# A change to a kernel

A Trainium2 kernel in raw Bass. Each change is traced through the code before it is run; then its result is given, and at the end why.

## The inputs

From the reference program:

~~~python
kernel_name = 'mk_decoder_postln_d1_seqx_r4_3ec612'
~~~

The reference program's inputs, by name, type and shape:

~~~text
x: float32 [8, 256, 256]
ctx_1024: float32 [8, 256, 256]
L0_attn_w_qkv: float32 [256, 768]
L0_attn_b_qkv: float32 [768]
L0_attn_w_proj: float32 [256, 256]
L0_attn_b_proj: float32 [256]
L0_xattn_Wq: float32 [256, 256]
L0_xattn_Wk: float32 [256, 256]
L0_xattn_Wv: float32 [256, 256]
L0_xattn_gru_wih: float32 [768, 256]
L0_xattn_gru_whh: float32 [768, 256]
L0_xattn_gru_bih: float32 [768]
L0_xattn_gru_bhh: float32 [768]
L0_xattn_slot_norm_w: float32 [256]
L0_xattn_input_norm_w: float32 [256]
L0_ffn_expert_sel: float32 [16, 256]
L0_ffn_keys: float32 [16, 256, 64]
L0_ffn_values: float32 [16, 64, 256]
L0_ffn_route_scale: float32 [1]
~~~

## The kernel

This version passes the check below. Parts that the changes do not touch are left out, as marked.

~~~python
from contextlib import ExitStack
import concourse.bass as bass
from concourse import mybir
F32, F32R, BF16 = mybir.dt.float32, mybir.dt.float32r, mybir.dt.bfloat16
ALU = mybir.AluOpType
ACT = mybir.ActivationFunctionType
AX = mybir.AxisListType
B, T, D = 8, 256, 256
P = 128
H, DH = 16, 16
NT = T // P
NC = D // P
G3 = 3 * D
NE, EH, TOPK = 16, 64, 4
NH = NE * EH // P
ITERS = 3
PAIRS = B // 2
LN_EPS, RMS_EPS = 1e-5, 1e-6
MASKED = -1e30
HI, LO = 0, 1
PASSES = ((HI, HI), (HI, LO), (LO, HI))
HI_FIRST = ((HI, HI), (LO, HI), (HI, LO))
UNITS = 2 * ITERS
QUADS = 4 * B
LEAD = 4
TAIL = 8
K_ROWS = 2 * 3 * DH
CROSS_LINKS = UNITS * 3 + 2 * 2
EXPERT_LINKS = 2 * 11
EXPERT_LINKS_BEFORE = 9
def due(per, i, k, back=0, step=1):
    return (i * per + (1 - back) * per + k) * step
def pair_of(quad, c):
    return 2 * (quad % 4) + c
def after(engine, signal, count):
    if count > 0:
        engine.wait_ge(signal, count)
def decoder_layer(nc, x, xT, ctx, w_qkv, w_proj, wq, wk, wv, wihT, whhT, eselT, keys, values, cols, lines, out):
    stack = ExitStack()
    with stack:
        def sb(name, shape, dt=F32, where=stack):
            return where.enter_context(nc.sbuf_tensor(name, shape, dt))
        def sem(name):
            return stack.enter_context(nc.semaphore(name))
        events = []
        passed = sem("passed")
        def event(name, per, step=1):
            events.append((sem(name), per * step))
            return events[-1][0]
# ... lines 50 to 131 left out
        q_rows = nc.dram_tensor("q_rows", (B, 8, 48, NC * T), F32, kind="Internal").ap()
        k_rows = nc.dram_tensor("k_rows", (B, 8, 48, NC * T), F32, kind="Internal").ap()
# ... lines 134 to 170 left out
        bank = [stack.enter_context(nc.psum_tensor(f"bank{n}", [P, 512], F32)) for n in range(8)]
        def halves(b):
            return bank[b][:, :].rearrange("p (a n) -> p a n", a=2)
# ... lines 174 to 226 left out
        def next_link():
            links[0] += 1
            return links[0]
        BESIDE = {(0, 0): [("neg", 4, 1), ("k", 2, 2)], (0, 1): [("k", 2, 3)], (1, 1): [("yT", 2, -1)],
# ... lines 231 to 235 left out
        BOUNDS = {"neg": (0, 16), "k": (2, 8), "q": (2, 8), "v": (1, 8), "yT": (0, 8), "y": (0, 8), "pr": (0, 8), "x1T": (0, 8)}
        QUADS_AND_TAIL = range(-LEAD, QUADS + TAIL)
# ... lines 238 to 245 left out
        BESIDE_BANK, BESIDE_FREE = {}, {}
# ... lines 247 to 257 left out
        def context(j):
            cT, kT, *vg = ((0, 1, 3, 2, 0), (1, 3, 2, 4, 5))[j]
            jobs = [(("cT", j), cT, cT_lo, 2, 2 + j + 1), (("kT", j), kT, kT_lo, 2, 2 + j + 1)]
            return jobs + [(("vg", 3 * j + g), vg[g], vg_lo, 6, 6 + 3 * j + g + 1) for g in range(3)]
        def front(u):
            return [(("ss", u), 0, ms_ok, UNITS, u + 1), (("sc", u), 3, sc_ok, UNITS, u + 1), (("rb", u), 1, rb_ok, UNITS, u + 1)]
        def mid(u):
            return [(("r", u), 4, r_ok, UNITS, u + 1), (("z", u), 5, zt_ok, UNITS, u + 1), (("hn", u), 6, g_ok, UNITS, u + 1),
                    (("tt", u), 2, tt_ok, UNITS, u + 1)]
        def back(u):
            return [(("xn", u), 7, np_ok, UNITS, u + 1)]
# ... lines 269 to 277 left out
        FIRST_BANK = {("cT", 0): (0, max_ok, 3 * QUADS), ("kT", 0): (1, max_ok, 3 * QUADS),
# ... lines 279 to 284 left out
        def context_bank(key, first):
            return FIRST_BANK[key][0] if first else BANK2[key]
        EXPERT_ORDER = [("gb", 0), ("gb", 1), ("gT", 1), ("h", 4), ("gb", 2), ("h", 5), ("gb", 3), ("h", 6),
# ... lines 288 to 290 left out
        AHEAD = (("tT", 0), ("tT", 1), ("lg", 0), ("lT", 0), ("lg", 1), ("gT", 0), ("lT", 1), ("h", 0), ("h", 1), ("h", 2), ("h", 3))
        FIRST_TEXT = (1, 3)
        LAST_TEXT = (0, 2)
# ... lines 294 to 305 left out
        def split3(pe, dst, left, right, first, last):
            for n, (a, b) in enumerate(PASSES):
                mm = pe.matmul(dst, left(a), right(b), start=first and n == 0, stop=last and n == 2,
                               skip_group_check=True)
            return mm
        def transpose4(pe, b, src):
            for c in range(2):
                for t in range(2):
                    mm = pe.transpose(halves(b)[:, c, t * P:(t + 1) * P], src(t, c), ident[:, :])
            return mm
        VG_ROWS = (((0, 2, 0),), ((0, 1, 0), (1, 1, 1)), ((0, 2, 1),))
        def f32(ap):
            return ap.bitcast(F32)
# ... lines 319 to 321 left out
            def rows(w, n):
                return w.rearrange("(c p) n -> p c n", p=P)
            def load_x(n):
                after(sp, u1_ok, n - 1)
                sp.dma_start(x_in[:, n % 2, :, :], x[n, :, :].rearrange("(t p) d -> p t d", p=P)).then_inc(x_arr[n % 2], 16)
            def load_xT(pair):
                after(sp, xT_lo, 2 * pair)
                sp.dma_start(xT_in[:, :, :], rows(xT[pair, :, :], NC)).then_inc(xT_arr, 16)
            def rows_of(mem, n):
                return mem[n, :, :, :].rearrange("s (a d) w -> s d a w", a=3)
# ... lines 332 to 356 left out
            def maxima(hh):
                n, half = hh // 2, hh % 2
                sp.wait_ge(neg_ok, hh + 1)
                for e in range(2):
                    sp.dma_start(f32(q_op[K_ROWS:K_ROWS + 1, n % 2, e, 4 * half:4 * half + 4, :]),
                                 f32(negT[4 * e:4 * e + 4, hh % 2, :])).then_inc(neg_in[hh % 2], 16)
# ... lines 363 to 465 left out
            def rstd(i, var, ev, std, k, slot):
                pool.wait_ge(var, due(2, i, k))
                pool.tensor_tensor(std[:, 1, :], std[:, 0, :], half_neg[:, :], ALU.pow).then_inc(ev, 1)
            def text_lo(piece):
                pool.wait_ge(xT_hi, piece + 1)
                pool.tensor_tensor(xT_hl[:, LO, piece % 2, :], xT_in[:, piece % 2, :], f32(xT_hl[:, HI, piece % 2, :]),
                                   ALU.subtract).then_inc(xT_lo, 1)
            def residual(n):
                pool.wait_ge(x_arr[n % 2], 16 * (n // 2 + 1))
                for t in range(NT):
                    r = pool.tensor_tensor(x_in[:, n % 2, t, :], x_in[:, n % 2, t, :], bp_row[:, :], ALU.add)
                r.then_inc(xr_ok, 1)
            def causal(tile, quad, third):
                pool.wait_ge(exp_ok, 3 * quad + third + 1)
                pool.affine_select(out=tile, in_=tile, compare_op=ALU.is_ge, fill=0.0, base=0,
                                   pattern=[[0, 4], [1, P]], channel_multiplier=-1).then_inc(sel_ok, 1)
            def inverse_std(n):
                pool.wait_ge(var1, n + 1)
                pool.tensor_tensor(std1[:, n % 2, 1, :], std1[:, n % 2, 0, :], half_neg[:, :], ALU.pow).then_inc(rstd1, 1)
            def context_scale(r):
                for j in range(2):
                    pool.wait_ge(c_mean, due(2, r, 2 + j + 1))
                    pool.tensor_tensor(c_rs[:, j, :], c_ms[:, j, :], half_neg[:, :], ALU.pow).then_inc(c_rstd, 1)
            def next_slots_lo(i, j):
                pool.wait_ge(sl_hi, due(6, i, 6 + j + 1))
                pool.wait_ge(sl_ok, due(8, i, 8 + j + 1))
                pool.tensor_tensor(slots_hl[:, j, LO, :, :], slots[:, j, :, :],
                                   f32(slots_hl[:, j, HI, :, :]), ALU.subtract).then_inc(sl_lo, 1)
            def slot_norm(i, u):
                j = u % 2
                pool.wait_ge(ms_ok, due(UNITS, i, u + 1))
                pool.tensor_tensor(s_rs[:, j, :], s_ms[:, j, :], half_neg[:, :], ALU.pow).then_inc(rs_ok, 1)
# ... lines 498 to 541 left out
                def attn_lo(u):
                    j = u % 2
                    pool.wait_ge(at_hi, due(UNITS, i, u + 1))
                    pool.tensor_tensor(attn_hl[:, j, LO, :, :], attn[:, j, :, :],
                                                    f32(attn_hl[:, j, HI, :, :]), ALU.subtract).then_inc(at_lo, 1)
# ... lines 547 to 586 left out
        def _(act):
            def copy(dst, src, **kw):
                return act.activation(dst, src, ACT.Copy, **kw)
            act.wait_ge(consts, 1)
            copy(warm[:, :], mean_col[:, :])
            def text_hi(piece):
                pair, c = divmod(piece, 2)
                act.wait_ge(xT_arr, 16 * (pair + 1))
                after(act, v_mm, 2 * pair)
                copy(xT_hl[:, HI, c, :], xT_in[:, c, :]).then_inc(xT_hi, 1)
            def operand_hi(n, mm, hl, bias, hi, b):
                pair, c = divmod(n, 2)
                act.wait_ge(mm, n + 1)
                for batch in range(2):
                    after(act, rows_out[batch], 16 * 6 * pair)
                act.activation(hl[:, HI, :, c, :], halves(b), ACT.Identity, bias=bias).then_inc(hi, 1)
            def queries_hi(n, b):
                operand_hi(n, q_mm, q_hl, bq_col[:, n % 2:n % 2 + 1], q_hi, b)
            def keys_hi(n, b):
                operand_hi(n, k_mm, k_hl, bq_col[:, NC + n % 2:NC + n % 2 + 1], k_hi, b)
            def maxima_out(hh):
                act.wait_ge(neg_mm, hh + 1)
                after(act, neg_in[hh % 2], 32 * (hh // 2))
                copy(negT[:, hh % 2, :], bank[BESIDE_BANK["neg", hh, 0]][0:8, 0:T]).then_inc(neg_ok, 1)
            def exps(quad, third):
                act.wait_ge(t_mm, 3 * quad + third + 1)
                after(act, pv_mm, quad - 2)
                dst = pT1[:, quad % 3, :, :] if third == 2 else pT0[:, quad % 3, 2 * third:2 * third + 2, :]
                act.activation(dst, bank[2 + (3 * quad + third) % 2][:, :].rearrange("p (h n) -> p h n", h=4 if third == 2 else 2),
                               ACT.Exp).then_inc(exp_ok, 1)
            def heads_out(n, half):
                act.wait_ge(pv_mm, 4 * n + 2 * half + 2)
                after(act, yT_mm, 2 * n)
                copy(a_sb[:, half, :], bank[4 + half][:, :]).then_inc(a_ok, 1)
            def heads_hi(n):
                act.wait_ge(y_mm, n + 1)
                after(act, pr_mm, n)
                copy(y_hl[:, HI, :, :], halves(BESIDE_BANK["y", n, 0])).then_inc(y_hi, 1)
            def text_out(n):
                act.wait_ge(x1T_mm, n + 1)
                copy(x1T[:, :, n * T:(n + 1) * T], halves(BESIDE_BANK["x1T", n, 0])).then_inc(x1T_ok, 1)
            def context_squares(r, j):
                act.wait_ge(c_arr[j], due(1, r, 2, step=16))
                for t in range(NT):
                    ins = act.activation(junk[:, j, t, :], c_in[:, j, t, :], ACT.Square, accum_out=c_ss[:, j, t:t + 1])
                ins.then_inc(c_sq, 1)
            def context_text_hi(r, j, first=False):
                act.wait_ge(cT_mm, due(2, r, 2 + j + 1))
                act.wait_ge(vg_mm, due(6, r, 6 + 3 * j))
                copy(cT_hl[:, HI, :, :], halves(context_bank(("cT", j), first))).then_inc(cT_hi, 1)
            def context_keys_hi(r, j, first=False):
                act.wait_ge(kT_mm, due(2, r, 2 + j + 1))
                src = halves(context_bank(("kT", j), first))
                for c in range(NC):
                    ins = act.activation(kT_hl[:, j, HI, c, :], src[:, c, :], ACT.Identity, scale=slot_col[:, c:c + 1])
                ins.then_inc(kT_hi, 1)
# ... lines 643 to 650 left out
            def context_hi(r, j):
                context_keys_hi(r, j)
                for g in range(3):
                    context_values_hi(r, j, g)
            def first_slots_hi(j):
                copy(slots_hl[:, j, HI, :, :], x1T[:, :, j * T:(j + 1) * T]).then_inc(sl_hi, 1)
# ... lines 657 to 724 left out
                    elif key == (1, 0) and 0 <= 2 * period - 1 < B:
                        heads_out(2 * period - 1, 1)
                    elif key == (2, 2) and 0 <= 2 * period - 1 < B:
                        heads_hi(2 * period - 1)
                    elif key == (3, 0) and 0 <= 2 * period < B:
                        heads_out(2 * period, 0)
                    elif key == (3, 1) and 0 <= 2 * period - 2 < B:
                        text_out(2 * period - 2)
                    elif key == (4, 2) and 1 <= period + 2 < PAIRS:
                        text_hi(2 * (period + 2))
                    elif key == (5, 0) and 0 <= 2 * period < B:
                        heads_out(2 * period, 1)
                    elif key == (5, 1) and 1 <= period + 2 < PAIRS:
                        text_hi(2 * (period + 2) + 1)
                    elif key == (6, 1) and 2 <= 2 * period + 4 < B:
                        queries_hi(2 * period + 4, BESIDE_BANK["q", 2 * period + 4, 0])
                    elif key == (6, 2) and 0 <= 2 * period < B:
                        heads_hi(2 * period)
                    elif key == (7, 0) and 0 <= 2 * period + 1 < B:
                        heads_out(2 * period + 1, 0)
                    elif key == (7, 1):
                        if 0 <= 2 * period - 1 < B:
                            text_out(2 * period - 1)
                        if 2 <= 2 * period + 5 < B:
                            queries_hi(2 * period + 5, BESIDE_BANK["q", 2 * period + 5, 0])
                    if 0 <= quad < QUADS:
                        exps(quad, third)
                first_context(quad)
            act.drain().then_inc(done[1], 1)
            act.wait_ge(done[1], 4)
            def expert_text_hi(i, j, b):
                act.wait_ge(tT_mm, due(2, i, j + 1))
                act.wait_ge(h_mm, due(8, i, 4 * j + 4, back=1))
                copy(x2T_hl[:, j, HI, :, :], halves(b)).then_inc(tT_hi, 1)
            def cross(i, last=False):
                def next_slots_hi(j):
                    act.wait_ge(hn_mm, due(UNITS, i, 5 + j))
                    copy(slots_hl[:, j, HI, :, :], x1T[:, :, bass.ds((i + 1) * (2 * T) + j * T, T)]).then_inc(sl_hi, 1)
                def start(u):
                    j = u % 2
                    act.wait_ge(sl_ok, due(8, i, u + 1 if u < UNITS else 8 + 1))
                    act.wait_ge(ss_mm, due(UNITS, i, u))
                    act.activation(sq[:, :, :], slots[:, j, :, :], ACT.Square).then_inc(sq_ok, 1)
                def scale(u):
                    act.wait_ge(rb_mm, due(UNITS, i, u + 1))
                    copy(rs_bc[:, u % 2, :], bank[1][:, 0:T]).then_inc(rb_ok, 1)
                def soft(u):
                    j = u % 2
                    act.wait_ge(smax_ok, due(UNITS, i, u + 1))
                    for t in range(NT):
                        r = act.activation(attn[:, j, t, :], attn[:, j, t, :], ACT.Exp, bias=s_max[:, j, t:t + 1],
                                           accum_out=s_sum[:, j, t:t + 1])
                    r.then_inc(e_ok, 1)
                def attn_hi(u):
                    j = u % 2
                    act.wait_ge(at_ok, due(UNITS, i, u + 1))
                    copy(attn_hl[:, j, HI, :, :], attn[:, j, :, :]).then_inc(at_hi, 1)
                def reset_gate(u):
                    act.wait_ge(r_mm, due(UNITS, i, u + 1))
                    for c in range(NC):
                        r = act.activation(gate_r[:, c, :], halves(4)[:, c, :], ACT.Tanh, scale=0.5, bias=brz_col[:, c:c + 1])
                    r.then_inc(r_ok, 1)
                def gates(u):
                    act.wait_ge(np_ok, due(UNITS, i, u + 1))
                    for c in range(NC):
                        r = act.activation(cand[:, c, :], gate_r[:, c, :], ACT.Tanh, bias=bih_col[:, 2 * NC + c:2 * NC + c + 1])
                    r.then_inc(n_ok, 1)
                    act.wait_ge(z_mm, due(UNITS, i, u + 1))
                    for c in range(NC):
                        r = act.activation(gate_z[:, c, :], halves(5)[:, c, :], ACT.Tanh, scale=0.5, bias=brz_col[:, NC + c:NC + c + 1])
                    r.then_inc(zt_ok, 1)
                def slots_hi(u):
                    j = u % 2
                    if u < UNITS - 2:
                        act.wait_ge(sl_ok, due(8, i, 2 + u + 1))
                        copy(slots_hl[:, j, HI, :, :], slots[:, j, :, :]).then_inc(sl_hi, 1)
                scale(0)
                soft(0)
                start(1)
                attn_hi(0)
                for u in range(UNITS):
                    if u + 1 < UNITS:
                        scale(u + 1)
                    reset_gate(u)
                    if u + 1 < UNITS:
                        soft(u + 1)
                    gates(u)
                    if u + 2 < UNITS:
                        start(u + 2)
                    slots_hi(u)
                    if u == 3 and not last:
                        context_squares(i, 0)
                        context_squares(i, 1)
                    if last and u < 4:
                        part, staged = ((keys_hl, st_keys), (values_hl, st_values))[u // 2]
                        half = slice(u % 2 * (NC if u < 2 else NH) // 2, (u % 2 + 1) * (NC if u < 2 else NH) // 2)
                        act.wait_ge(ffn_in, 32)
                        act.wait_ge(consts, 26)
                        copy(part[:, HI, half, :], staged[:, half, :]).then_inc(ffn_hi, 1)
                    if u == 4 and not last:
                        context_text_hi(i, 0)
                    if u + 1 < UNITS:
                        attn_hi(u + 1)
                    if u == 4 and not last:
                        context_hi(i, 0)
                        context_text_hi(i, 1)
                    if u == 4 and last:
                        act.wait_ge(ffn_lo, 4)
                        expert_text_hi(0, 0, FIRST_TEXT[0])
                        expert_text_hi(0, 1, FIRST_TEXT[1])
                if not last:
                    next_slots_hi(0)
                    start(UNITS)
                    context_hi(i, 1)
                    next_slots_hi(1)
            with act.Fori(0, PAIRS - 1) as i:
                cross(i)
            cross(PAIRS - 1, last=True)
            def text(i, j, first=False):
                if first:
                    act.wait_ge(uT_mm, due(2, PAIRS - 1, 2))
                else:
                    act.wait_ge(x2_ok, due(2, PAIRS - 1, 2))
                act.wait_ge(tT_mm, due(2, i, j + 1, back=1))
                copy(x2f[:, j, :, :], x2[:, bass.ds(i * (2 * NT) + j * NT, NT), :]).then_inc(xf_ok, 1)
            def exp_logits(i, j, b):
                act.wait_ge(lT_mm, due(2, i, j + 1))
                if j:
                    act.wait_ge(gt_ok, due(2, i, 1))
                else:
                    act.wait_ge(gt_ok, due(2, i, 2, back=1))
                act.activation(prb[:, :, 0:NE], bank[b][:, 0:NT * NE].rearrange("p (t e) -> p t e", t=NT),
                               ACT.Exp, scale=-1.0).then_inc(lx_ok, 1)
            def gates_hi(i, j, b):
                act.wait_ge(gT_mm, due(2, i, j + 1))
                act.wait_ge(gb_mm, due(8, i, 4 * j + 4, back=1))
                copy(gateT_hl[0:NE, j, :], bank[b][0:NE, 0:T]).then_inc(gT_hi, 1)
            def relu(i, n):
                act.wait_ge(h_mm, due(8, i, n + 1))
                if n >= 4:
                    act.wait_ge(h_lo, due(8, i, n - 3))
                else:
                    act.wait_ge(h_lo, due(8, i, 8 + n - 3, back=1))
                act.activation(hid[:, n % 4, :, :], halves(4 + n % 2), ACT.Relu).then_inc(h_relu, 1)
            def experts(i, last, first=False):
                def hidden_hi(n):
                    j, g = n // 4, n % 4
                    act.wait_ge(h_ok, due(8, i, n + 1))
                    act.wait_ge(o_mm, due(2, i, j + 1, back=1))
                    copy(hid_hl[:, j, HI, 2 * g:2 * g + 2, :], hid[:, g, :, :]).then_inc(h_hi, 1)
                if first:
                    hidden_hi(0)
                    exp_logits(0, 1, 1)
                else:
                    gates_hi(i, 1, 1)
                    hidden_hi(0)
                relu(i, 4)
                hidden_hi(1)
                if not last:
                    text(i + 1, 0, first)
                relu(i, 5)
                hidden_hi(2)
                if not last:
                    text(i + 1, 1, first)
                relu(i, 6)
                if first:
                    gates_hi(0, 1, 1)
                hidden_hi(3)
                relu(i, 7)
                if not last:
                    expert_text_hi(i + 1, 0, 0)
                hidden_hi(4)
                hidden_hi(5)
                hidden_hi(6)
                hidden_hi(7)
                if not last:
                    expert_text_hi(i + 1, 1, 1)
                    exp_logits(i + 1, 0, 0)
                    gates_hi(i + 1, 0, 0)
                    exp_logits(i + 1, 1, 1)
                    for n in range(4):
                        relu(i + 1, n)
            relu(0, 0)
            exp_logits(0, 0, FIRST_TEXT[0])
            for n in range(1, 4):
                relu(0, n)
            gates_hi(0, 0, FIRST_TEXT[0])
            experts(0, False, True)
            with act.Fori(1, PAIRS - 1) as i:
                experts(i, False)
            experts(PAIRS - 1, True)
        @block.vector
        def _(dve):
            def sub_hi(dst, src, hi):
                return dve.tensor_tensor(dst, src, f32(hi), ALU.subtract)
            prep = [0]
            def step(ins):
                ins.then_inc(prep_dve, 1)
                prep[0] += 1
                dve.wait_ge(prep_dve, prep[0])
            def text_lo(piece):
                dve.wait_ge(xT_hi, piece + 1)
                sub_hi(xT_hl[:, LO, piece % 2, :], xT_in[:, piece % 2, :], xT_hl[:, HI, piece % 2, :]).then_inc(xT_lo, 1)
            def operand_lo(n, hl, bias, hi, lo, b):
                dve.wait_ge(hi, n + 1)
                dve.scalar_tensor_tensor(hl[:, LO, :, n % 2, :], halves(b), bias, f32(hl[:, HI, :, n % 2, :]),
                                         ALU.add, ALU.subtract).then_inc(lo, 1)
            def queries_lo(n, b):
                operand_lo(n, q_hl, bq_col[:, n % 2:n % 2 + 1], q_hi, q_lo, b)
            def keys_lo(n, b):
                operand_lo(n, k_hl, bq_col[:, NC + n % 2:NC + n % 2 + 1], k_hi, k_lo, b)
            def values_out(n, b):
                dve.wait_ge(v_mm, n + 1)
                after(dve, pv_mm, 4 * (n - 2))
                for t in range(NT):
                    r = dve.tensor_tensor(v_aug[:, n % 3, t, :, 0:DH], halves(b)[:, t, :].rearrange("p (h d) -> p h d", d=DH),
                                          bv_row[:, :].rearrange("p (h d) -> p h d", d=DH), ALU.add)
                r.then_inc(v_ok, 1)
            def maxima(quad, third):
                hh, s2 = quad // 2, quad % 2
                fill = 3 * quad + third
                dve.wait_ge(n_mm, fill + 1)
                after(dve, neg_mm, hh - 1)
                if third == 0:
                    dst = neg_max[:, hh % 2, 0, :].rearrange("p (e s c) -> p s c e", s=2, c=2)[:, s2, :, :]
                    src = bank[fill % 2][:, :].rearrange("p (c e n) -> p c e n", c=2, e=2)
                else:
                    dst = neg_max[:, hh % 2, 1, :].rearrange("p (e s c) -> p s c e", s=2, c=2)[:, s2, third - 1, :]
                    src = halves(fill % 2)
                dve.tensor_reduce(dst, src, AX.X, ALU.max, negate=True).then_inc(max_ok, 1)
            def inverse_sums(n):
                dve.wait_ge(yT_mm, 2 * n + 2)
                after(dve, yn_ok, 2 * n)
                for qt in range(NT):
                    r = dve.reciprocal(inv[:, qt, :].unsqueeze(2),
                                       bank[BESIDE_BANK["yT", n, qt]][:, :].rearrange("p (h w) -> p h w", w=2 * DH)[:, :, DH:DH + 1])
                r.then_inc(inv_ok, 1)
            def heads(n, qt):
                dve.wait_ge(inv_ok, n + 1)
                after(dve, y_mm, n)
                dve.tensor_tensor(y_nat[:, qt, :].rearrange("p (h d) -> p h d", d=DH),
                                  bank[BESIDE_BANK["yT", n, qt]][:, :].rearrange("p (h w) -> p h w", w=2 * DH)[:, :, 0:DH],
                                  inv[:, qt, :].unsqueeze(2).to_broadcast([P, H, DH]), ALU.mult).then_inc(yn_ok, 1)
            def heads_lo(n):
                dve.wait_ge(y_hi, n + 1)
                sub_hi(y_hl[:, LO, :, :], halves(BESIDE_BANK["y", n, 0]), y_hl[:, HI, :, :]).then_inc(y_lo, 1)
            def residual(n):
                dve.wait_ge(pr_mm, n + 1)
                dve.wait_ge(xr_ok, n + 1)
                after(dve, x1T_mm, n - 1)
                dve.tensor_tensor(u1[:, n % 2, :, :], halves(BESIDE_BANK["pr", n, 0]), x_in[:, n % 2, :, :], ALU.add).then_inc(u1_ok, 1)
            def variance(n):
                dve.wait_ge(u1_ok, n + 1)
                for t in range(NT):
                    ins = dve.bn_stats(stats1[:, t, :], u1[:, n % 2, t, :])
                ins.then_inc(ln1, 1)
                dve.wait_ge(ln1, 2 * n + 1)
                for t in range(NT):
                    ins = dve.bn_aggr(mv1[:, n % 2, t, :], stats1[:, t, :])
                ins.then_inc(ln1, 1)
                dve.wait_ge(ln1, 2 * n + 2)
                dve.tensor_scalar(std1[:, n % 2, 0, :], mv1[:, n % 2, :, 1], LN_EPS, None, ALU.add).then_inc(var1, 1)
            def norm(n):
                dve.wait_ge(rstd1, n + 1)
                for t in range(NT):
                    ins = dve.tensor_scalar(u1[:, n % 2, t, :], u1[:, n % 2, t, :], mv1[:, n % 2, t, 0:1], std1[:, n % 2, 1, t:t + 1],
                                            ALU.subtract, ALU.mult)
                ins.then_inc(x1_ok, 1)
            def context_mean(r):
                for j in range(2):
                    dve.wait_ge(c_sq, due(2, r, 2 + j + 1))
                    dve.tensor_scalar(c_ms[:, j, :], c_ss[:, j, :], 1.0 / D, RMS_EPS, ALU.mult, ALU.add).then_inc(c_mean, 1)
            def context_text_lo(r, j, first=False):
                dve.wait_ge(cT_hi, due(2, r, 2 + j + 1))
                sub_hi(cT_hl[:, LO, :, :], halves(context_bank(("cT", j), first)), cT_hl[:, HI, :, :]).then_inc(cT_lo, 1)
            def context_keys_lo(r, j, first=False):
                dve.wait_ge(kT_hi, due(2, r, 2 + j + 1))
                src = halves(context_bank(("kT", j), first))
                for c in range(NC):
                    ins = dve.scalar_tensor_tensor(kT_hl[:, j, LO, c, :], src[:, c, :], slot_col[:, c:c + 1],
                                                   f32(kT_hl[:, j, HI, c, :]), ALU.mult, ALU.subtract)
                ins.then_inc(kT_lo, 1)
            def context_values_lo(r, j, g, first=False):
                dve.wait_ge(vg_hi, due(6, r, 6 + 3 * j + g + 1))
                src = halves(context_bank(("vg", 3 * j + g), first))
                for row, size, t in VG_ROWS[g]:
                    rows = slice(2 * g + row, 2 * g + row + size)
                    ins = dve.scalar_tensor_tensor(vg_hl[:, j, LO, rows, :], src[:, row:row + size, :], c_rs[:, j, t:t + 1],
                                                   f32(vg_hl[:, j, HI, rows, :]), ALU.mult, ALU.subtract)
                ins.then_inc(vg_lo, 1)
            def context_lo(r, j):
                context_keys_lo(r, j)
                for g in range(3):
                    context_values_lo(r, j, g)
            def first_slots(j):
                dve.wait_ge(x1T_ok, j + 1)
                dve.wait_ge(t_mm, 3 * (QUADS - 4))
                dve.tensor_copy(slots[:, j, :, :], x1T[:, :, j * T:(j + 1) * T]).then_inc(sl_ok, 1)
            def first_context(quad):
                if quad == QUADS - 5:
                    context_mean(-1)
                elif quad == QUADS - 4:
                    context_text_lo(-1, 0, True)
                    first_slots(0)
                elif quad == QUADS - 3:
                    context_keys_lo(-1, 0, True)
                    first_slots(1)
                elif quad == QUADS - 2:
                    context_values_lo(-1, 0, 0, True)
                elif quad == QUADS - 1:
                    context_values_lo(-1, 0, 1, True)
                elif quad == QUADS:
                    context_values_lo(-1, 0, 2, True)
                    context_text_lo(-1, 1, True)
                elif quad == QUADS + 1:
                    context_keys_lo(-1, 1, True)
                    dve.wait_ge(ss_mm, due(UNITS, -1, UNITS + 1))
                    dve.tensor_scalar(s_ms[:, 0, :], bank[FIRST_BANK["ss", UNITS][0]][:, 0:NT], RMS_EPS, None, ALU.add).then_inc(ms_ok, 1)
                elif quad == QUADS + 2:
                    context_values_lo(-1, 1, 0, True)
                    dve.tensor_copy(c_now[:, :, :], c_rs[:, :, :]).then_inc(c_kept, 1)
                elif quad == QUADS + 3:
# ... lines 1047 to 1139 left out
            def layer_norm(i, chain, per, src, stats, mv, std, var, rstd, k, result, ok):
                moments(i, chain, per, src, stats, mv, std, var)
                normal(i, src, mv, std, rstd, k, result, ok)
            def normal(i, src, mv, std, rstd, k, result, ok):
                dve.wait_ge(rstd, due(2, i, k))
                for t in range(NT):
                    ins = dve.tensor_scalar(result(t), src(t), mv[:, t, 0:1], std[:, 1, t:t + 1], ALU.subtract, ALU.mult)
                ins.then_inc(ok, 1)
            def expert_text_lo(i, j, b):
                dve.wait_ge(tT_hi, due(2, i, j + 1))
                sub_hi(x2T_hl[:, j, LO, :, :], halves(b), x2T_hl[:, j, HI, :, :]).then_inc(tT_lo, 1)
            def logits(i, j, b):
                dve.wait_ge(lg_mm, due(2, i, j + 1))
                dve.tensor_copy(logT[:, j, :], bank[b][0:NE, 0:T]).then_inc(lg_ok, 1)
            def route(i, r, j):
                def linked():
                    dve.wait_ge(expert_chain, i * EXPERT_LINKS + next_link())
                dve.wait_ge(lx_ok, due(2, r, j + 1))
                dve.tensor_scalar(prb[:, :, 0:NE], prb[:, :, 0:NE], 1.0, None, ALU.add).then_inc(expert_chain, 1)
                linked()
                dve.reciprocal(prb[:, :, 0:NE], prb[:, :, 0:NE]).then_inc(expert_chain, 1)
                linked()
                dve.sem_inc(passed, 1)
                for t in range(NT):
                    ins = dve.max(top8[:, t, :], prb[:, t, 0:NE])
                ins.then_inc(expert_chain, 1)
                linked()
                dve.memset(top8[:, :, TOPK:], -1.0).then_inc(expert_chain, 1)
                linked()
                dve.sem_inc(passed, 1)
                for t in range(NT):
                    ins = dve.match_replace(prbx[:, t, :], top8[:, t, :], prb[:, t, :], 0.0)
                ins.then_inc(expert_chain, 1)
                linked()
                dve.wait_ge(gT_mm, due(2, r, 1) if j else due(2, r, 2, back=1))
                dve.tensor_tensor(gate[:, :, :], prb[:, :, 0:NE], prbx[:, :, 0:NE], ALU.subtract).then_inc(expert_chain, 1)
                linked()
                dve.tensor_reduce(gsum[:, :], gate[:, :, :], AX.X, ALU.add).then_inc(expert_chain, 1)
                linked()
                dve.tensor_scalar(gsum[:, :], gsum[:, :], 1e-9, None, ALU.max).then_inc(expert_chain, 1)
                linked()
                dve.reciprocal(ginv[:, :], gsum[:, :]).then_inc(expert_chain, 1)
                linked()
                for t in range(NT):
                    ins = dve.tensor_scalar(gate[:, t, :], gate[:, t, :], ginv[:, t:t + 1], route_col[:, 0:1], ALU.mult, ALU.mult)
                ins.then_inc(gt_ok, 1)
            def gates_lo(i, j, b):
                dve.wait_ge(gT_hi, due(2, i, j + 1))
                sub_hi(gateT_hl[32:32 + NE, j, :], bank[b][0:NE, 0:T], gateT_hl[0:NE, j, :]).then_inc(gT_lo, 1)
            def cross(i, last=False):
                links[0] = 0
                def next_slots(j):
                    dve.wait_ge(uT_mm, due(2, i, j + 1))
                    dve.tensor_copy(slots[:, j, :, :], x1T[:, :, bass.ds((i + 1) * (2 * T) + j * T, T)]).then_inc(sl_ok, 1)
                def mean_square(u):
                    j = u % 2
                    dve.wait_ge(ss_mm, due(UNITS, i, u + 1))
                    dve.tensor_scalar(s_ms[:, j, :], bank[0][:, 0:NT], RMS_EPS, None, ALU.add).then_inc(ms_ok, 1)
                def soft(u):
                    j = u % 2
                    dve.wait_ge(sc_mm, due(UNITS, i, u + 1))
                    dve.wait_ge(rb_ok, due(UNITS, i, u + 1))
                    dve.wait_ge(c_kept, due(1, i, 1))
                    for t in range(NT):
                        r = dve.scalar_tensor_tensor(attn[:, j, t, :], halves(3)[:, t, :], c_now[:, j, t:t + 1], rs_bc[:, j, :],
                                                     ALU.mult, ALU.mult)
                    r.then_inc(sc_ok, 1)
                    dve.wait_ge(sc_ok, due(UNITS, i, u + 1))
                    dve.tensor_reduce(s_max[:, j, :], attn[:, j, :, :], AX.X, ALU.max, negate=True).then_inc(smax_ok, 1)
                def soft_sum(u):
                    j = u % 2
                    dve.wait_ge(e_ok, due(UNITS, i, u + 1))
                    dve.reciprocal(s_inv[:, j, :], s_sum[:, j, :]).then_inc(z_ok, 1)
                def totals(u):
                    dve.wait_ge(tt_mm, due(UNITS, i, u + 1))
                    dve.tensor_scalar(tot[:, :], bank[2][:, 0:T], RMS_EPS, None, ALU.add).then_inc(tt_ok, 1)
                    dve.wait_ge(tt_ok, due(UNITS, i, u + 1))
                    dve.reciprocal(inv_tot[:, :], tot[:, :]).then_inc(it_ok, 1)
                def weights(u):
                    j = u % 2
                    dve.wait_ge(it_ok, due(UNITS, i, u + 1))
                    for t in range(NT):
                        r = dve.scalar_tensor_tensor(attn[:, j, t, :], attn[:, j, t, :], s_inv[:, j, t:t + 1], inv_tot[:, :],
                                                     ALU.mult, ALU.mult)
                    r.then_inc(at_ok, 1)
                def reset_gate(u):
                    dve.wait_ge(r_ok, due(UNITS, i, u + 1))
                    dve.tensor_scalar(gate_r[:, :, :], gate_r[:, :, :], 0.5, 0.5, ALU.mult, ALU.add).then_inc(cross_chain, 1)
                    dve.wait_ge(cross_chain, i * CROSS_LINKS + next_link())
                    dve.wait_ge(hn_mm, due(UNITS, i, u + 1))
                    for c in range(NC):
                        r = dve.scalar_tensor_tensor(gate_r[:, c, :], halves(6)[:, c, :], bhh_col[:, 2 * NC + c:2 * NC + c + 1],
                                                     gate_r[:, c, :], ALU.add, ALU.mult)
                    r.then_inc(g_ok, 1)
                def gates(u):
                    j = u % 2
                    dve.wait_ge(g_ok, due(UNITS, i, u + 1))
                    dve.wait_ge(xn_mm, due(UNITS, i, u + 1))
                    dve.tensor_tensor(gate_r[:, :, :], halves(7), gate_r[:, :, :], ALU.add).then_inc(np_ok, 1)
                    if last and u == UNITS - 1:
                        logits(0, 0, FIRST_TEXT[0])
                        logits(0, 1, FIRST_TEXT[1])
                    dve.wait_ge(n_ok, due(UNITS, i, u + 1))
                    dve.tensor_tensor(diff[:, :, :], slots[:, j, :, :], cand[:, :, :], ALU.subtract).then_inc(cross_chain, 1)
                    dve.wait_ge(cross_chain, i * CROSS_LINKS + next_link())
                    dve.wait_ge(zt_ok, due(UNITS, i, u + 1))
                    dve.scalar_tensor_tensor(diff[:, :, :], gate_z[:, :, :], 1.0, diff[:, :, :], ALU.add, ALU.mult).then_inc(cross_chain, 1)
                    dve.wait_ge(cross_chain, i * CROSS_LINKS + next_link())
                    dve.scalar_tensor_tensor(slots[:, j, :, :], diff[:, :, :], 0.5, cand[:, :, :], ALU.mult, ALU.add).then_inc(sl_ok, 1)
                def residual(j):
                    dve.wait_ge(sl_ok, due(8, i, 7 + j))
                    dve.tensor_tensor(slots[:, j, :, :], slots[:, j, :, :],
                                      x1T[:, :, bass.ds(i * (2 * T) + j * T, T)], ALU.add).then_inc(uu_ok, 1)
                def between(u):
                    if u < UNITS:
                        totals(u)
                    if u < UNITS:
                        weights(u)
                    if u + 1 < UNITS:
                        mean_square(u + 1)
                def norm(j):
                    dve.wait_ge(uT_mm, due(2, i, j + 1))
                    layer_norm(i, cross_chain, CROSS_LINKS, lambda t: halves(BANK2["uT", j])[:, t, :], stats2, mv2, std2, var2, rstd2, j + 1,
                               lambda t: x2[:, bass.ds(i * (2 * NT) + j * NT + t, 1), :], x2_ok)
                soft(0)
                soft_sum(0)
                between(0)
                for u in range(UNITS):
                    if u + 1 < UNITS:
                        soft(u + 1)
                    reset_gate(u)
                    if u + 1 < UNITS:
                        soft_sum(u + 1)
                    gates(u)
                    if u == 4 and not last:
                        context_text_lo(i, 0)
                    between(u + 1)
                    if u == 4 and last:
                        expert_text_lo(0, 0, FIRST_TEXT[0])
                        expert_text_lo(0, 1, FIRST_TEXT[1])
                    if u == 3 and not last:
                        context_mean(i)
                    if u == 4:
                        residual(0)
                        if not last:
                            context_lo(i, 0)
                            context_text_lo(i, 1)
                residual(1)
                if last:
                    assert links[0] == CROSS_LINKS - 4
                    links[0] = 0
                    route(0, 0, 0)
                    assert links[0] == EXPERT_LINKS_BEFORE
                    gates_lo(0, 0, FIRST_TEXT[0])
                if not last:
                    next_slots(0)
                    norm(0)
                if not last:
                    context_lo(i, 1)
                    next_slots(1)
                    dve.wait_ge(c_rstd, due(2, i, 2 + 2))
                    dve.tensor_copy(c_now[:, :, :], c_rs[:, :, :]).then_inc(c_kept, 1)
                    mean_square(UNITS)
                    norm(1)
                    assert links[0] == CROSS_LINKS
            with dve.Fori(0, PAIRS - 1) as i:
                cross(i)
            cross(PAIRS - 1, last=True)
            def last_norm(j):
                counted, links[0] = links[0], CROSS_LINKS - 4 + 2 * j
                dve.wait_ge(uT_mm, due(2, PAIRS - 1, j + 1))
                layer_norm(PAIRS - 1, cross_chain, CROSS_LINKS, lambda t: halves(LAST_TEXT[j])[:, t, :], stats2, mv2, std2, var2, rstd2,
                           j + 1, lambda t: x2[:, 2 * NT * (PAIRS - 1) + j * NT + t, :], x2_ok)
                links[0] = counted
            def experts(i, last, first=False):
                links[0] = EXPERT_LINKS_BEFORE * (1 if first else 2)
                def gated(n):
                    dve.wait_ge(h_relu, due(8, i, n + 1))
                    dve.wait_ge(gb_mm, due(8, i, n + 1))
                    dve.tensor_tensor(hid[:, n % 4, :, :], halves(6 + n % 2), hid[:, n % 4, :, :], ALU.mult).then_inc(h_ok, 1)
                gated(0)
                if not first:
                    gates_lo(i, 1, 1)
                gated(1)
                if first:
                    route(0, 0, 1)
                gated(2)
                if first:
                    gates_lo(0, 1, 1)
                gated(3)
                if first:
                    last_norm(0)
                gated(4)
                if first:
                    last_norm(1)
                gated(5)
                if not last:
                    expert_text_lo(i + 1, 0, 0)
                gated(6)
                gated(7)
                if not last:
                    logits(i + 1, 0, 0)
                    expert_text_lo(i + 1, 1, 1)
                    route(i, i + 1, 0)
                    logits(i + 1, 1, 1)
                for j in range(2):
                    if j and not last:
                        gates_lo(i + 1, 0, 0)
                    dve.wait_ge(o_mm, due(2, i, j + 1))
                    dve.wait_ge(y_ok, due(2, i, 1 if j else 2, back=1 - j))
                    dve.tensor_tensor(u3[:, :, :], halves(2 + j), x2[:, bass.ds(i * (2 * NT) + j * NT, NT), :], ALU.add).then_inc(u3_ok, 1)
                    dve.wait_ge(u3_ok, due(2, i, j + 1))
                    dve.wait_ge(stored[j], due(1, i, 1, back=1, step=16))
                    moments(i, expert_chain, EXPERT_LINKS, lambda t: u3[:, t, :], stats3, mv3, std3, var3)
                    if j and not last:
                        route(i, i + 1, 1)
                    normal(i, lambda t: u3[:, t, :], mv3, std3, rstd3, j + 1, lambda t: y_out[:, j, t, :], y_ok)
                assert last or links[0] == 2 * EXPERT_LINKS_BEFORE + EXPERT_LINKS
            experts(0, False, True)
            with dve.Fori(1, PAIRS - 1) as i:
                experts(i, False)
            experts(PAIRS - 1, True)
        @block.tensor
        def _(pe):
            def project(b, n, pair, which):
                for c in range(NC):
                    mm = split3(pe, bank[b][:, :], lambda a: wqkv_hl[:, a, which, c, n * P:(n + 1) * P],
                                lambda a: xT_hl[:, a, c, :], c == 0, c == 1)
                return mm
            def values_of(b, n):
                j = n % 2
                for t in range(NT):
                    at = j * T + t * P
                    for c in range(NC):
                        mm = split3(pe, halves(b)[:, t, :], lambda a: xT_hl[:, a, c, at:at + P],
                                    lambda a: wqkv_hl[:, a, 2, c, :], c == 0, c == 1)
                mm.then_inc(v_mm, 1)
            def natural(quad, third):
                n, fill = quad // 4, 3 * quad + third
                b = fill % 2
                if third == 0 and quad % 2 == 0:
                    pe.wait_ge(ops_in[n % 2][quad // 2 % 2], 16 * 3 * (n // 2 + 1))
                after(pe, max_ok, fill - 1)
                if third == 0:
                    for c in range(2):
                        for e in range(2):
                            pe.matmul(bank[b][:, (2 * c + e) * P:(2 * c + e + 1) * P], q_op[0:K_ROWS, n % 2, e, pair_of(quad, c), 0:P],
                                      k_op[0:K_ROWS, n % 2, pair_of(quad, c), 0:P], start=c + e == 0, stop=False, skip_group_check=True)
                    mm = pe.matmul(bank[b][:, :].rearrange("p (h n) -> p h n", h=4), ident16[:, :], mask16[:, :, :],
                                   start=False, stop=True, skip_group_check=True)
                else:
                    c = third - 1
                    for e in range(2):
                        pe.matmul(halves(b)[:, e, :], q_op[0:K_ROWS, n % 2, e, pair_of(quad, c), P:],
                                  k_op[0:K_ROWS, n % 2, pair_of(quad, c), :], start=e == 0, stop=False, skip_group_check=True)
                    mm = pe.matmul(halves(b)[:, :, P:], ident16[:, :], mask16[:, 0:2, :], start=False, stop=True, skip_group_check=True)
                mm.then_inc(n_mm, 1)
            def turned(quad, third):
                n, fill = quad // 4, 3 * quad + third
                b = 2 + fill % 2
                if third == 0 and quad % 2 == 0:
                    hh = quad // 2
                    pe.wait_ge(neg_in[hh % 2], 32 * (hh // 2 + 1))
                after(pe, exp_ok, fill - 1)
                if third < 2:
                    mm = pe.matmul(halves(b), k_op[:, n % 2, pair_of(quad, third), 0:P],
                                   q_op[:, n % 2, :, pair_of(quad, third), :], start=True, stop=True)
                else:
                    for c in range(2):
                        mm = pe.matmul(halves(b)[:, c, :].rearrange("p (e n) -> p e n", e=2), k_op[:, n % 2, pair_of(quad, c), P:],
                                       q_op[:, n % 2, :, pair_of(quad, c), P:], start=c == 0, stop=c == 1, skip_group_check=True)
                mm.then_inc(t_mm, 1)
            def heads(quad):
                n, s = divmod(quad, 4)
                b = 4 + s // 2
                if s == 0:
                    pe.wait_ge(v_ok, n + 1)
                if s % 2 == 0:
                    after(pe, a_ok, 2 * (n - 1) + s // 2 + 1)
                pe.wait_ge(sel_ok, 2 * quad + 2)
                for t in range(NT):
                    for j in range(4):
                        mm = pe.matmul(halves(b)[32 * j:32 * j + 32, s % 2, t * P:], v_aug[:, n % 3, t, 4 * s + j, :],
                                       pT0[:, quad % 3, j, :] if t == 0 else pT1[:, quad % 3, j, :],
                                       start=s % 2 == 0 and t == 0, stop=s % 2 == 1 and t == 1, skip_group_check=True)
                mm.then_inc(pv_mm, 1)
            def bank_beside(name, n, part=0):
                if BESIDE_FREE[name, n, part] is not None:
                    pe.wait_ge(*BESIDE_FREE[name, n, part])
                return BESIDE_BANK[name, n, part]
            def work_beside(name, n):
                if name == "neg":
                    b = bank_beside(name, n)
                    pe.wait_ge(max_ok, 6 * n + 6)
                    for qt in range(NT):
                        mm = pe.transpose(bank[b][0:8, qt * P:(qt + 1) * P], neg_max[:, n % 2, qt, :], ident[:, :])
                    mm.then_inc(neg_mm, 1)
                elif name in ("q", "k"):
                    b = bank_beside(name, n)
                    pe.wait_ge(xT_lo, 2 * (n // 2) + 2)
                    project(b, n % 2, n // 2, 0 if name == "q" else 1).then_inc(q_mm if name == "q" else k_mm, 1)
                elif name == "v":
                    values_of(bank_beside(name, n), n)
                elif name == "yT":
                    pe.wait_ge(a_ok, 2 * n + 2)
                    for qt in range(NT):
                        b = bank_beside(name, n, qt)
                        for s in range(4):
                            mm = pe.transpose(bank[b][:, s * P:(s + 1) * P], a_sb[:, s // 2, s % 2 * T + qt * P:s % 2 * T + (qt + 1) * P],
                                              ident[:, :])
                        mm.then_inc(yT_mm, 1)
                elif name == "y":
                    b = bank_beside(name, n)
                    pe.wait_ge(yn_ok, 2 * n + 2)
                    transpose4(pe, b, lambda t, c: y_nat[:, t, c * P:(c + 1) * P]).then_inc(y_mm, 1)
                elif name == "pr":
                    b = bank_beside(name, n)
                    pe.wait_ge(y_lo, n + 1)
                    for t in range(NT):
                        for c in range(NC):
                            mm = split3(pe, halves(b)[:, t, :], lambda a: y_hl[:, a, c, t * P:(t + 1) * P],
                                        lambda a: wproj_hl[:, a, c, :], c == 0, c == 1)
                    mm.then_inc(pr_mm, 1)
                else:
                    b = bank_beside(name, n)
                    pe.wait_ge(x1_ok, n + 1)
                    transpose4(pe, b, lambda t, c: u1[:, n % 2, t, c * P:(c + 1) * P]).then_inc(x1T_mm, 1)
            def free_bank(r, key, first):
                b, read, count = FIRST_BANK[key] if first else bank_free(jobs2, r, key)
                pe.wait_ge(read, count)
                return b
            def context_text(r, j, first=False):
                b = free_bank(r, ("cT", j), first)
                pe.wait_ge(c_arr[j], due(1, r, 2, step=16))
                transpose4(pe, b, lambda t, c: c_in[:, j, t, c * P:(c + 1) * P]).then_inc(cT_mm, 1)
            def context_keys(r, j, first=False):
                pe.wait_ge(cT_lo, due(2, r, 2 + j + 1))
                b = free_bank(r, ("kT", j), first)
                for m in range(NC):
                    for c in range(NC):
                        mm = split3(pe, halves(b)[:, m, :], lambda a: qk_w_hl[:, a, c, m * P:(m + 1) * P],
                                    lambda a: cT_hl[:, a, c, :], c == 0, c == 1)
                mm.then_inc(kT_mm, 1)
# ... lines 1483 to 1490 left out
            def context_values(r, j):
                for g in range(3):
                    context_values_of(r, j, g)
# ... lines 1494 to 1583 left out
            def text_logits(i, j, b):
                pe.wait_ge(tT_lo, due(2, i, j + 1))
                for c in range(NC):
                    mm = split3(pe, bank[b][0:NE, 0:T], lambda a: eselT_hl[:, a, c, :], lambda a: x2T_hl[:, j, a, c, :], c == 0, c == 1)
                mm.then_inc(lg_mm, 1)
# ... lines 1589 to 1594 left out
            def turned_gates(i, j, b):
                pe.wait_ge(gt_ok, due(2, i, j + 1))
                for t in range(NT):
                    mm = pe.transpose(bank[b][0:NE, t * P:(t + 1) * P], gate[:, t, :], ident[:, :])
                mm.then_inc(gT_mm, 1)
# ... lines 1600 to 1608 left out
                def start(u):
                    mean_squares(i, u)
                    scores(i, u)
                    scales(i, u)
# ... lines 1613 to 1649 left out
                def text(j):
                    b, read, count = bank_free(jobs2, i, ("uT", j), last)
                    if last and j:
                        b, read, count = LAST_TEXT[1], tt_ok, due(UNITS, i, UNITS)
                    pe.wait_ge(read, count)
                    pe.wait_ge(uu_ok, due(2, i, j + 1))
                    transpose4(pe, b, lambda c, t: slots[:, j, c, t * P:(t + 1) * P]).then_inc(uT_mm, 1)
# ... lines 1657 to 1704 left out
            def text(j):
                transpose4(pe, j, lambda t, c: x2f[:, j, t, c * P:(c + 1) * P]).then_inc(tT_mm, 1)
# ... lines 1707 to 1754 left out
    def of(name):
        return _np.asarray(inputs[name])
    def by_column(name):
        return of(name).reshape(-1, P).T
# ... lines 1759 to 1772 left out
def kernel(**inputs):
# ... lines 1774 to 1779 left out
    for name, a in laid_out(inputs).items():
        a = _np.ascontiguousarray(a)
        arrays[f"in_{name}_dram"] = a
        args[name] = nc.dram_tensor(f"in_{name}_dram", a.shape, _mybir.dt.from_np(a.dtype), kind="ExternalInput").ap()
    args["out"] = nc.dram_tensor("out_dram", (B, T, D), _mybir.dt.float32, kind="ExternalOutput").ap()
# ... lines 1785 to 1788 left out
~~~

## The check

Each version is built for the chip and then run in the instruction-level simulator with its race detector on. The run must end, and the outputs must be finite and agree with the reference within bounds. A version can fail by a data race, a semaphore race, a deadlock, NaN or inf, wrong values, a read of memory that it has not written, or a refusal by the build. The simulator fills memory that was never written with NaN and refuses most reads of bytes that still belong to an earlier tile.

## Change 1, to the kernel above

~~~diff
--- before.py
+++ after.py
@@ -872,28 +872,27 @@
                     act.wait_ge(h_ok, due(8, i, n + 1))
                     act.wait_ge(o_mm, due(2, i, j + 1, back=1))
                     copy(hid_hl[:, j, HI, 2 * g:2 * g + 2, :], hid[:, g, :, :]).then_inc(h_hi, 1)
+                hidden_hi(0)
                 if first:
-                    hidden_hi(0)
                     exp_logits(0, 1, 1)
                 else:
                     gates_hi(i, 1, 1)
-                    hidden_hi(0)
+                hidden_hi(1)
                 relu(i, 4)
-                hidden_hi(1)
                 if not last:
                     text(i + 1, 0, first)
+                hidden_hi(2)
                 relu(i, 5)
-                hidden_hi(2)
                 if not last:
                     text(i + 1, 1, first)
+                hidden_hi(3)
                 relu(i, 6)
                 if first:
                     gates_hi(0, 1, 1)
-                hidden_hi(3)
+                hidden_hi(4)
                 relu(i, 7)
                 if not last:
                     expert_text_hi(i + 1, 0, 0)
-                hidden_hi(4)
                 hidden_hi(5)
                 hidden_hi(6)
                 hidden_hi(7)
~~~

### Trace

1. The diff has one hunk, in ACT's `experts(i, last, first)`. Each line is a move.
 - `hidden_hi(0)` is hoisted above the `if first` branch; for not-first it now precedes `gates_hi(i, 1, 1)`.
 - `hidden_hi(1)` moves before `relu(i, 4)`.
 - `hidden_hi(2)` moves before `relu(i, 5)`.
 - `hidden_hi(3)` moves before `relu(i, 6)`, hence also before the first-only `gates_hi(0, 1, 1)`.
 - `hidden_hi(4)` moves before `relu(i, 7)` and `expert_text_hi(i + 1, 0, 0)`.
 Touched: `hid`, `hid_hl`, `gateT_hl`, `x2T_hl`, banks 0, 1, 4 and 5, semaphores `h_ok`, `o_mm`, `h_hi`, `h_mm`, `h_lo`, `h_relu`, `gT_mm`, `gT_hi`, `gb_mm`, `tT_mm`, `tT_hi`. No shape, operand or increment changes.

2. Counting rule. `due(per, i, k)` with back=0 gives `i*per + per + k`, so counts carry one round of offset. The line that supplies it is left out, but `gates_lo(0, 0, ...)` waits for `gT_hi` at due(2,0,1) = 3 after only `gates_hi(0, 0, FIRST_TEXT[0])`, so a base of 2 is what the passing version lives with. In the same way `h_ok` starts at 8 and `gated(n)` takes it to 9+n in round 0.

3. `hidden_hi(0)` hoisted, not-first trip (i = 1). It waits `h_ok` ≥ due(8,1,1) = 17, from `gated(0)`. Does DVE need `gates_hi(1,1,1)` before that? DVE runs `gated(0)`, then `if not first: gates_lo(i, 1, 1)`. `gated(0)` waits `h_relu` and `gb_mm` only; `relu(1, 0)` was issued at the end of the preceding `experts`, and `EXPERT_ORDER` puts `("gb", 0)` ahead of `("gT", 1)`. This closes. In the first trip `hidden_hi(0)` was already in front of `exp_logits`, so nothing changes.

4. `hidden_hi(1)` before `relu(i, 4)`. It needs `gated(1)`. Not-first: DVE's `gates_lo(i,1,1)` precedes it and waits for `gT_hi`, which ACT's `gates_hi(i,1,1)` has already incremented earlier in the queue. First: `gated(1)` directly follows `gated(0)`. `relu(0..3)` are issued already and `("gb", 1)` is second in the order. Closed.

5. `hidden_hi(2)` before `relu(i, 5)`. It needs `gated(2)`. First trip: DVE does `if first: route(0, 0, 1)` in between, which waits `lx_ok` at due(2,0,2) = 4. ACT's `exp_logits(0, 1, 1)` sits two places earlier, so that arrives. `("gb", 2)` comes after `("h", 4)`, whose bank 4 was read by `relu(2)`, and before `("h", 5)`. No need of `relu(5)`. Closed.

6. `hidden_hi(3)`, first trip. It waits `h_ok` ≥ due(8,0,4) = 12, so `gated(3)` must have run. What stands before `gated(3)` on DVE?
 - `gated(2)`, taking `h_ok` to 11.
 - `if first: gates_lo(0, 1, 1)`, whose first line is `dve.wait_ge(gT_hi, due(2, i, j + 1))` = due(2,0,2) = 4.
 - then `gated(3)`.

 Who raises `gT_hi` from 3 to 4? Only `gates_hi` carries `.then_inc(gT_hi, 1)` in the printed lines: `gates_hi(0, 0, FIRST_TEXT[0])` gave 3, and the second is `gates_hi(0, 1, 1)`.

7. Where is that call now? ACT's first-trip queue reads: `hidden_hi(2)`, `relu(5)`, `text(1, 1, True)`, `hidden_hi(3)`, `relu(6)`, `gates_hi(0, 1, 1)`, `hidden_hi(4)`. ACT stops in `hidden_hi(3)` with `h_ok` = 11, wanting 12. DVE stops in `gates_lo(0, 1, 1)` with `gT_hi` = 3, wanting 4. Each waits for an instruction queued behind the other's wait; the Trainium skill describes ScalarE and VectorE queues as strict FIFO, so neither can be passed. The old order had `gates_hi(0, 1, 1)` ahead of `hidden_hi(3)`, which broke this cycle.

8. Could another engine break it? Apart from the starting counts of step 2, `h_ok` is incremented only in DVE's `gated`, eight per round as its per of 8 requires; `gT_hi` has two per round, both from ACT. Nothing is left for a hidden incrementer.

9. Not-first `hidden_hi(3)`: DVE has no `gates_lo` between `gated(2)` and `gated(3)` there, so only the first trip is hit. `hidden_hi(4)` before `relu(7)` needs `gated(4)`, hence `relu(4)` and gb 4; the tail of `EXPERT_ORDER` is left out, but an h 7 ahead of it would need only bank 5 read by `relu(5)`, already issued.

10. Weighing: no new memory access appears, and the moved ones keep their waits. The cycle between `hidden_hi(3)` and `gates_lo(0, 1, 1)` does not depend on timing and is met in the straight-line `experts(0, False, True)`. The forecast is a deadlock between ACT and DVE.

Verdict before the run: it deadlocks (chance of passing: 2 in 100).

### Result

The version deadlocked.

~~~text
DeadlockException: Deadlock detected!
simulate(): machine quiescent with 43 timeline(s) still parked — deadlock:
  core 0 I-1837: parked on SemWait { wait: SyncWait { sync_type: semaphore, id: 230, ant_name: Some("h_ok"), wait_mode: sem_ge_imm, wait_value: Some(12), wait_reg: None }, receive_overhead_ns: 4 }
  core 0 I-3417: parked on SemWait { wait: SyncWait { sync_type: semaphore, id: 225, ant_name: Some("gT_hi"), wait_mode: sem_ge_imm, wait_value: Some(4), wait_reg: None }, receive_overhead_ns: 7 }
  core 0 I-395: parked on SemWait { wait: SyncWait { sync_type: semaphore, id: 237, ant_name: Some("y_ok"), wait_mode: sem_ge_reg, wait_value: None, wait_reg: Some("SP_tmp_392") }, receive_overhead_ns: 0 }
  core 0 I-7220: parked on SemWait { wait: SyncWait { sync_type: semaphore, id: 226, ant_name: Some("gT_lo"), wait_mode: sem_ge_imm, wait_value: Some(4), wait_reg: None }, receive_overhead_ns: 29 }
[cut]
~~~

## Trying a fix

Steps 6 and 7 found this fault: `h_ok` at 12 is the wait of `hidden_hi(3)`, and `gT_hi` at 4 that of `gates_lo(0, 1, 1)`. The list is cut. With DVE's order kept, `gates_hi(0, 1, 1)` must precede `hidden_hi(3)`; moving it up keeps that call ahead of `relu(i, 6)`.

~~~diff
--- before.py
+++ after.py
@@ -886,8 +886,8 @@
                 if not last:
                     text(i + 1, 1, first)
+                if first:
+                    gates_hi(0, 1, 1)
                 hidden_hi(3)
                 relu(i, 6)
-                if first:
-                    gates_hi(0, 1, 1)
                 hidden_hi(4)
                 relu(i, 7)
~~~

`gates_hi(0, 1, 1)` now raises `gT_hi` to 4 before ACT waits for `h_ok` at 12, so `gated(3)` can run. The new risk is its wait on `gT_mm` ahead of `relu(i, 6)`. DVE's `gated(6)` comes after that gate work, and h 6 and h 7 need only `relu(4)` and `relu(5)`. The left-out PE order could still hide a stall around `hidden_hi(4)`, but that is unlikely. No increment changes. Chance of passing: 92 in 100.

The patched version passed the check.

The run confirms that the deadlock is gone and that the moved wait on `gT_mm` brings no new one; the patched version was not run on a chip. The patch cures the fault and keeps all five moves of `hidden_hi`. In exchange, `relu(0, 6)` now queues behind `gates_hi(0, 1, 1)`. In the forecast, "h 6 and h 7 need only `relu(4)` and `relu(5)`" is a guess at left-out PE lines.

## Why change 1 failed

The deciding rule comes from the code's waits and from the Trainium skill's strict FIFO queues for ScalarE and VectorE: a wait must not stand in front of an instruction that its own producer needs. Before the change, ACT issued the first-only gate copy ahead of its fourth hidden copy, and that protected the same DVE order. A chip would hang on the same cycle (not run).

The trace in hindsight. The forecast was right, and by the real cause. Steps 6 and 7 decided it. The message confirms the two awaited values; it does not print the counts reached.

Step 5 is false in a detail: `exp_logits(0, 1, 1)` "sits two places earlier". It is the fourth call before `hidden_hi(2)`, with `hidden_hi(1)`, `relu(i, 4)` and `text` between; the closing still holds.

Step 9 rested partly on the left-out tail of `EXPERT_ORDER`, and did not follow `last_norm(0)` in front of `gated(4)`. The patched version keeps `hidden_hi(4)` ahead of `relu(i, 7)` and passes, which settles those doubts. Step 2's starting counts rested on a left-out line; the awaited values in the message bear out the `due` arithmetic but do not show those starting counts.

To carry over. When a wait is moved earlier on one in-order engine queue, list everything standing before its producer on the other engine, in the first-trip variant too, and check that none of it waits, directly or through a further engine, for an instruction the move has just overtaken.
